# A change to a kernel

A Trainium2 kernel in raw Bass. Each change is traced through the code before it is run; then its result is given, and at the end why.

## The inputs

From the reference program:

~~~python
kernel_name = 'mk_gps_d1_gnn_r8_3b8bc5'
~~~

The reference program's inputs, by name, type and shape:

~~~text
x: float32 [1250, 512]
src: int32 [20000]
dst: int32 [20000]
edge_type_2: int32 [20000]
L0_gnn_basis1: float32 [30, 512, 512]
L0_gnn_att1: float32 [2, 30]
L0_gnn_gate_w1: float32 [2, 512, 1]
L0_gnn_root1: float32 [512, 512]
L0_gnn_bias1: float32 [512]
L0_gnn_basis2: float32 [30, 512, 512]
L0_gnn_att2: float32 [2, 30]
L0_gnn_gate_w2: float32 [2, 512, 1]
L0_gnn_root2: float32 [512, 512]
L0_gnn_bias2: float32 [512]
L0_mix_ln1_g: float32 [2, 512]
L0_mix_ln1_b: float32 [2, 512]
L0_mix_ln2_g: float32 [2, 512]
L0_mix_ln2_b: float32 [2, 512]
L0_mix_Wq: float32 [2, 512, 512]
L0_mix_bq: float32 [2, 512]
L0_mix_Wk: float32 [2, 512, 512]
L0_mix_bk: float32 [2, 512]
L0_mix_Wv: float32 [2, 512, 512]
L0_mix_bv: float32 [2, 512]
L0_mix_Wo: float32 [2, 512, 512]
L0_mix_bo: float32 [2, 512]
L0_mix_proj: float32 [2, 256, 64]
L0_mix_W1: float32 [2, 512, 2048]
L0_mix_b1: float32 [2, 2048]
L0_mix_W2: float32 [2, 2048, 512]
L0_mix_b2: float32 [2, 512]
L0_ffn_Wq: float32 [512, 1024]
L0_ffn_bq: float32 [1024]
L0_ffn_keys: float32 [8, 2, 256, 64]
L0_ffn_w_down: float32 [65536, 512]
L0_ffn_w_up: float32 [65536, 512]
~~~

## The kernel

This version passes the check below. Parts that the changes do not touch are left out, as marked.

~~~python
from contextlib import ExitStack
import concourse.bass as bass
from concourse import mybir
F32 = mybir.dt.float32
I32 = mybir.dt.int32
U32 = mybir.dt.uint32
ALU = mybir.AluOpType
ACT = mybir.ActivationFunctionType
AX = mybir.AxisListType.X
ds = bass.ds
NODES, DIM, EDGES = 1250, 512, 20000
P = 125
TILES = NODES // P
PAIRS = TILES // 2
PT = 2 * P
KC = DIM // 128
BASES, RELS = 30, 2
HEADS, HD, FEATS = 8, 64, 256
HID = 4 * DIM
HC = HID // 128
HH = HC // 2
GROUPS = EDGES // P
CELLS = RELS * NODES * NODES
COLT = RELS * TILES
NORM = HD ** -0.25
EPS_K = 1e-4
# ... lines 27 to 36 stand in the diff
        def sb(name, shape, dt=F32):
            return ctx.enter_context(nc.sbuf_tensor(name, shape, dt))
        def sem(name):
            return ctx.enter_context(nc.semaphore(name))
# ... lines 41 to 44 left out
        xn_d = dram("xn_d", [NODES, DIM])
        res_d = dram("res_d", [NODES, DIM])
        adj_zero = adj[0:CELLS, :].rearrange("(z p f w) o -> z p f (w o)", z=5, p=P, f=4)
        adj_2d = adj[0:CELLS, :].rearrange("(k r) o -> k (r o)", r=NODES)
        def tok(ap):
            return ap.rearrange("(t p) d -> p t d", p=P)
        h = sb("h", [P, TILES, DIM])
        ident = sb("ident", [128, 128])
        ones = sb("ones", [HEADS, P])
# ... lines 54 to 60 left out
        big = sb("big", [128, 20480])
        qv = sb("qv", [128, 10200])
        stage = sb("stage", [128, 5120])
        ctx_flat = sb("ctx_flat", [128, 2 * HEADS * (HD + 1)])
        ctx_sb = ctx_flat[:, :].rearrange("p (u d) -> p u d", u=2 * HEADS)
        st6 = sb("st6", [P, TILES, 6])
        mv = sb("mv", [P, TILES, 2])
        rs = sb("rs", [P, 4, TILES])
        small = sb("small", [P, 408])
        psum = [ctx.enter_context(nc.psum_tensor(f"bank{i}", [128, 512], F32)) for i in range(8)]
        def view(region, at, shape, parts=128):
            n = 1
            for s in shape:
                n *= s
            v = region[0:parts, at:at + n]
            if len(shape) == 2:
                v = v.rearrange("p (a b) -> p a b", a=shape[0])
            if len(shape) == 3:
                v = v.rearrange("p (a b c) -> p a b c", a=shape[0], b=shape[1])
            return v
        c_g1, c_b1, c_g2, c_b2, c_bq, c_bk = (cols[:, 4 * i:4 * i + 4] for i in range(6))
        c_h1 = cols[:, 24:24 + HC]
# ... lines 83 to 85 left out
        b_2 = b_v
        zst = view(stage, 0, [2, DIM], P)
        y_t = view(stage, 1024, [KC, PT])
# ... lines 89 to 101 left out
        diag = small[:, 0:160].rearrange("p (t s h) -> p t s h", t=TILES, s=2)
# ... lines 103 to 110 left out
        w1_sb = view(big, 0, [KC, HID])
        w2_sb = view(big, 8192, [HC, DIM])
        act_t = view(big, 16384, [HH, PT])
        wrel = qv[:, 0:8192].rearrange("p (l r k) -> p l r k", l=2, r=2)
        zrel = view(big, 0, [COLT, DIM], P)
        xroot = view(big, 10240, [TILES, DIM], P)
        x1 = view(big, 15360, [TILES, DIM], P)
        wflat = wreg[:, :, :].rearrange("p a b -> p (a b)")
        slabs = [region[0:P, 0:5000].rearrange("p (s c r) -> p s c r", s=2, c=COLT) for region in (wflat, qv)]
        root_sb = wflat[:, 5120:7168].rearrange("p (k n) -> p k n", k=KC)
        gx = view(stage, 0, [2, DIM], P)
        gx_t = view(stage, 1024, [2, 4 * P])
        gate = small[:, 400:404].rearrange("p (j r) -> p j r", j=2)
        keybd = wflat[:, 4096:8192].rearrange("p (h n) -> p h n", h=PKH)
# ... lines 125 to 131 stand in the diff
        acc = view(qv, 1024, [DIM], P)
        xl_t = view(qv, 1536, [4 * P])
        pq_t = view(qv, 2048, [PKH, P])
        top_v = view(qv, 3072, [PKH, 2, TOPK], P)
        top_i = qv[0:P, 3200:3328].bitcast(U32).rearrange("p (h s k) -> p h s k", h=PKH, s=2)
        top_f = view(qv, 3328, [PKH, 2, TOPK], P)
        sums = view(qv, 3456, [PKH, TOPK * TOPK], P)
        best_v = view(qv, 3968, [PKH, TOPK], P)
        best_i = qv[0:P, 4032:4096].bitcast(U32).rearrange("p (h k) -> p h k", h=PKH)
        best_hi = qv[0:P, 4096:4160].bitcast(U32)
        best_lo = qv[0:P, 4160:4224].bitcast(U32)
        hi_f = view(qv, 4224, [PKH * TOPK], P)
        lo_f = view(qv, 4288, [PKH * TOPK], P)
        pick = view(qv, 4352, [PKH, TOPK, TOPK], P)
        pick_a = view(qv, 4864, [SLOTS], P)
        pick_b = view(qv, 4928, [SLOTS], P)
        slot_f = view(qv, 4992, [SLOTS], P)
        slots = qv[0:P, 5056:5120].bitcast(I32)
# ... lines 150 to 156 stand in the diff
        wts = view(qv, 5368, [RING], P)
        iota8 = view(qv, 5384, [TOPK], P)
        iota8_u = qv[0:P, 5392:5400].bitcast(I32)
        s_xin = sem("x_loaded")
        s_const = sem("constants_made")
        s_edge = sem("edges_loaded")
        s_cell = sem("cells_step")
        s_cellp = sem("cells_transposed")
        s_cellsb = sem("cells_t_copied")
        s_cellw = sem("cells_t_written")
        s_cellb = sem("cells_broadcast")
        s_code = sem("edge_code_made")
        s_idx = sem("edge_index_made")
        s_adjz = sem("adjacency_zeroed")
        s_stg = sem("group_index_staged")
        s_adj = sem("group_added")
        s_ln = sem("ln0_step")
        s_xnw = sem("xn_written")
        s_att = sem("att_loaded")
        block = ctx.enter_context(nc.Block())
        cellb = big[0:P, :].rearrange("p (c w) -> p c w", c=PAIRS)
        CHUNK = GROUPS // PAIRS
        e_raw = qv[0:P, 5000:5480].bitcast(I32).rearrange("p (s g) -> p s g", s=3)
        e_f = view(qv, 5480, [3, GROUPS], P)
        cell_ts = view(qv, 5960, [2, P])
        cell, code, flag, trash = (view(ctx_flat, 256 + GROUPS * n, [GROUPS], P) for n in range(4))
        wmask = view(ctx_flat, 256 + 4 * GROUPS, [P], P)
        zbuf = wflat[0:P, 6144:6144 + CELLS // (20 * P)]
        e_idx = sb("e_idx", [P, GROUPS], I32)
# ... lines 186 to 199 stand in the diff
            nc.vector.tensor_scalar(v, src, EPS_LN, None, ALU.add).then_inc(s, 1)
            dve.wait_ge(s, n + 1)
            nc.vector.tensor_scalar(yi, vi, -0.5, MAGIC, ALU.mult, ALU.add).then_inc(s, 1)
            n += 2
            for _ in range(4):
                dve.wait_ge(s, n)
                nc.vector.tensor_tensor(t, y, y, ALU.mult).then_inc(s, 1)
                dve.wait_ge(s, n + 1)
                nc.vector.tensor_tensor(t, t, v, ALU.mult).then_inc(s, 1)
                dve.wait_ge(s, n + 2)
                nc.vector.tensor_scalar(t, t, -0.5, 1.5, ALU.mult, ALU.add).then_inc(s, 1)
                dve.wait_ge(s, n + 3)
                nc.vector.tensor_tensor(y, y, t, ALU.mult).then_inc(s, 1)
# ... lines 213 to 216 left out
        def setup_pool():
            nc.gpsimd.memset(ident[:, :], 0.0).then_inc(s_const, 1)
# ... lines 219 to 234 left out
        def adjacency_pool(pool):
            pool.wait_ge(s_idx, 4)
            pool.wait_ge(s_adjz, 5 * 16)
            def add_group(g):
# ... lines 239 to 245 stand in the diff
            add_group(0)
            with pool.Fori(1, GROUPS) as g:
                pool.wait_ge(s_adj, g * 16)
                add_group(g)
        def setup_sp(sp):
            sp.dma_start(h[:, :, :], tok(a["x"])).then_inc(s_xin, 16)
# ... lines 252 to 262 left out
            sp.dma_start(tok(xn_d), h[:, :, :]).then_inc(s_xnw, 16)
# ... lines 264 to 313 left out
        ADDS = dict(w=13 * 16, pj=32, pjT=1, pjS=4, v1=1, stat=2 * TILES + RSQ, z=TILES, yT_pe=KC * PAIRS, yT=KC * PAIRS, q_pe=KC * PAIRS,
                    sq=2 * KC * PAIRS, k=KC * PAIRS, k_pe=KC * PAIRS, v_pe=TILES, v=TILES, dg_pe=PAIRS, dg=PAIRS,
                    kd_pe=4 * TILES, kmx=4 * TILES, kd=4 * TILES, gmx=5, gmx_pe=2, ksub=TILES, kx=TILES, kf=TILES, ctx_pe=TILES, cT=4, cT_pe=1, ctx=4,
                    qs=PAIRS, qd_pe=4 * TILES, qm=4 * TILES, qn=4 * TILES, qx=4 * TILES, qT_pe=4 * TILES, qT=4 * TILES, o_pe=TILES,
                    rd=2 * TILES, o=2 * TILES, oT_pe=TILES, oT=TILES, at_pe=TILES, hat=2 * TILES, mw=48, ln2=2 * TILES + RSQ,
                    z2=TILES, y2_pe=KC * PAIRS, y2=KC * PAIRS, f1_pe=HC * PAIRS, f1=HC * PAIRS, f2_pe=TILES, hf=2 * TILES)
# ... lines 320 to 327 left out
        def sq1(ap):
            return ap.rearrange("p a b -> p (a b)")
# ... lines 330 to 347 left out
        def bases_sp(sp, l=0):
# ... lines 349 to 454 left out
            def turn(i):
                pe.wait_ge(m["z"], l * ADDS["z"] + i * 2 + 2)
                pe.wait_ge(m["dg"], l * ADDS["dg"] + i + 1)
                for c in range(KC):
                    for j in range(2):
                        mm = nc.tensor.transpose(psum[c // 2][:, 256 * (c % 2) + P * j:256 * (c % 2) + P * j + P],
                                                 zst[:, j, 128 * c:128 * c + 128], ident[0:P, 0:P])
                    mm.then_inc(m["yT_pe"], 1)
# ... lines 463 to 510 left out
            def scale(i):
                for c in range(KC):
                    act.wait_ge(m["yT_pe"], l * ADDS["yT_pe"] + i * KC + 2 * (c // 2) + 2 + KC)
                    nc.scalar.activation(y_t[:, c, :], psum[c // 2][:, 256 * (c % 2):256 * (c % 2) + PT], ACT.Identity,
                                         bias=c_b1[:, c:c + 1], scale=c_g1[:, c:c + 1]).then_inc(m["yT"], 1)
# ... lines 516 to 627 left out
                def turn(j):
                    act.wait_ge(m["oT_pe"], l * ADDS["oT_pe"] + i * 2 + j + 1)
                    nc.scalar.activation(o_t[:, j, :], psum[2][:, 0:4 * P], ACT.Copy).then_inc(m["oT"], 1)
# ... lines 631 to 711 left out
        def norm2(dve, l, i):
            dve.wait_ge(m["y2_pe"], l * ADDS["y2_pe"] + i * KC + KC)
            for j in range(2):
                nc.vector.tensor_scalar(zst[:, j, :], sq1(h[:, ds(i * 2 + j, 1), :]), sq1(mv[:, ds(i * 2 + j, 1), 0:1]), rs[:, 3, ds(i * 2 + j, 1)],
                                        ALU.subtract, ALU.mult).then_inc(m["z2"], 1)
        def ffn_take(dve, l, i):
            for j in range(2):
                ht = sq1(h[:, ds(i * 2 + j, 1), :])
                dve.wait_ge(m["f2_pe"], l * ADDS["f2_pe"] + i * 2 + j + 1)
                nc.vector.tensor_tensor(ht, psum[5 + j][0:P, :], ht, ALU.add).then_inc(m["hf"], 1)
                dve.wait_ge(m["hf"], l * ADDS["hf"] + i * 4 + 2 * j + 3)
                nc.vector.tensor_tensor(ht, ht, b_2, ALU.add).then_inc(m["hf"], 1)
# ... lines 724 to 747 left out
        def ffn_turn_pe(pe, l, i):
            pe.wait_ge(m["z2"], l * ADDS["z2"] + i * 2 + 2)
            for c in range(KC):
                for j in range(2):
                    mm = nc.tensor.transpose(psum[c // 2][:, 256 * (c % 2) + P * j:256 * (c % 2) + P * j + P],
                                             zst[:, j, 128 * c:128 * c + 128], ident[0:P, 0:P])
                mm.then_inc(m["y2_pe"], 1)
        def ffn_body_pe(pe, l, i, between=None):
# ... lines 756 to 775 left out
        def mlp_start_pe(pe, l):
            pe.wait_ge(m["mw"], l * ADDS["mw"] + 48)
            pe.wait_ge(m["hat"], l * ADDS["hat"] + 2 + 2 * TILES)
        def mlp_pe(pe):
            mlp_start_pe(pe, 0)
            pe.sem_inc(m["f1"], 4)
            pe.sem_inc(m["hf"], 2)
# ... lines 783 to 786 left out
        def ffn_scale_act(act, l, i):
            for c in range(KC):
                act.wait_ge(m["y2_pe"], l * ADDS["y2_pe"] + i * KC + 2 * (c // 2) + 2 + KC)
                nc.scalar.activation(y_t[:, c, :], psum[c // 2][:, 256 * (c % 2):256 * (c % 2) + PT], ACT.Identity,
                                     bias=c_b2[:, c:c + 1], scale=c_g2[:, c:c + 1]).then_inc(m["y2"], 1)
        def ffn_gelu_act(act, l, i):
            for n in range(HC):
                act.wait_ge(m["f1_pe"], l * ADDS["f1_pe"] + i * HC + n + 1)
                nc.scalar.activation(act_t[:, n % HH, :], psum[F1_BANKS[n % 4]][:, 0:PT], ACT.Gelu, bias=c_h1[:, n:n + 1]).then_inc(m["f1"], 1)
# ... lines 796 to 886 left out
        def gcn_act(act, gl):
            g = g_sem[gl]
            act.sem_inc(g["gt"], 2)
            act.sem_inc(g["xT_pe"], 2)
            with act.Fori(0, PAIRS) as i:
# ... lines 892 to 894 left out
                for j in range(2):
# ... lines 896 to 898 left out
                    for r in range(RELS):
                        act.wait_ge(g["z_pe"], i * 6 + 3 * j + r + 1)
                        nc.scalar.activation(sq1(zrel[:, ds(i * 2 + (j + r * TILES), 1), :]), psum[2 + 3 * j + r][0:P, :], ACT.Identity,
                                             scale=gate[:, j, r:r + 1]).then_inc(g["z"], 1)
        def gcn_dve(dve, gl):
# ... lines 904 to 908 left out
            with dve.Fori(0, PAIRS) as i:
                if gl == 1:
                    dve.wait_ge(g["xT_pe"], i * 2 + 2)
                    nc.vector.tensor_copy(gx, x1[:, ds(i * 2, 2), :]).then_inc(g["x"], 1)
                for j in range(2):
                    dve.wait_ge(g["z_pe"], i * 6 + 3 * j + 3)
                    nc.vector.tensor_tensor(sq1(xroot[:, ds(i * 2 + j, 1), :]), psum[4 + 3 * j][0:P, :], b_g, ALU.add).then_inc(g["r"], 1)
            with dve.Fori(0, PAIRS) as i:
                if gl == 1:
                    dve.wait_ge(g["st"], i * 16 + 16)
                for j in range(2):
                    dve.wait_ge(g["agg"], i * 2 + j + 3)
                    t = i * 2 + j
                    dst = sq1(x1[:, ds(t, 1), :]) if gl == 0 else gx[:, j, :]
                    nc.vector.tensor_tensor(dst, psum[j][0:P, :], sq1(xroot[:, ds(t, 1), :]), ALU.add).then_inc(g["out"], 1)
                    dve.wait_ge(g["out"], i * 4 + 2 * j + 5)
                    if gl == 0:
                        nc.vector.tensor_scalar(dst, dst, 0.0, None, ALU.max).then_inc(g["out"], 1)
# ... lines 927 to 947 stand in the diff
                for hh in range(PKH):
                    sp.dma_start(keys_st[:, 2 * hh:2 * hh + 2, HALF * half:HALF * half + HALF],
                                 a["L0_ffn_keys"][hh, half].rearrange("(n p) d -> p n d", p=128)).then_inc(p_keys, 16)
            sp.dma_start(wqf, a["L0_ffn_Wq"].rearrange("(k p) n -> p k n", p=128)).then_inc(p_w, 16)
            sp.dma_start(c_bqf, a["L0_ffn_bq"].rearrange("(h p) -> p h", p=128), allow_slow_non_contiguous=True).then_inc(p_w, 16)
# ... lines 953 to 997 stand in the diff
            for u in range(2 * PKH):
# ... lines 999 to 1057 stand in the diff
            for s in range(2):
                for b in range(4):
# ... lines 1060 to 1210 stand in the diff
            mlp_loads_sp(sp, 0)
            bases_sp(sp)
            gcn_sp(sp, 0)
# ... lines 1214 to 1218 left out
        def _(pool):
# ... lines 1220 to 1223 left out
        def _(pe):
# ... lines 1225 to 1235 left out
        def _(act):
# ... lines 1237 to 1247 left out
        def _(dve):
# ... lines 1249 to 1259 left out
def kernel(**inputs):
    import numpy as np
    import concourse.bacc as bacc
# ... lines 1263 to 1268 stand in the diff
        aps[name] = nc.dram_tensor("in_" + name, v.shape, mybir.dt.from_np(v.dtype), kind="ExternalInput").ap()
    out = nc.dram_tensor("out", (NODES, DIM), F32, kind="ExternalOutput").ap()
    build(nc, aps, out)
    r = run_bass_kernel_spmd(nc, [arrays], core_ids=[0])
    return r.results[0]["out"]
~~~

## The check

Each version is built for the chip and then run in the instruction-level simulator with its race detector on. The run must end, and the outputs must be finite and agree with the reference within bounds. A version can fail by a data race, a semaphore race, a deadlock, NaN or inf, wrong values, a read of memory that it has not written, or a refusal by the build. The simulator fills memory that was never written with NaN and refuses most reads of bytes that still belong to an earlier tile.

## Change 1, to the kernel above

~~~diff
--- before.py
+++ after.py
@@ -27,10 +27,9 @@
 EPS_LN = 1e-5
 PKH, NKEYS, TOPK, HALF = 8, 256, 8, 64
 SLOTS = PKH * TOPK
-RING = 16
+RING = 8
 ROUNDS = SLOTS // RING
 DRING = 8
-HOLD = 8
 MAGIC = float(0x5F3759DF)
 def build(nc, a, out):
     with ExitStack() as ctx:
@@ -125,7 +124,8 @@
         wqf = wflat[:, 0:4096].rearrange("p (k n) -> p k n", k=KC)
         diags = view(stage, 2024, [DRING, P], P)
         res_p = view(stage, 3024, [2, DIM], P)
-        ring = [region[0:P, at + DIM * n:at + DIM * n + DIM] for region, at, count in ((qv, 5592, 9), (ctx_flat, 0, 2), (stage, 4048, 2), (big, 18384, 3))
+        ROW = 2 * DIM
+        ring = [region[0:P, at + ROW * n:at + ROW * n + ROW] for region, at, count in ((qv, 5592, 4), (ctx_flat, 0, 1), (stage, 4048, 1), (big, 18384, 2))
                 for n in range(count)]
         mvm = small[:, 0:4].rearrange("p (j s) -> p j s", j=2)
         xl = view(qv, 0, [2, DIM], P)
@@ -150,7 +150,7 @@
         probs = view(qv, 5120, [PKH, TOPK], P)
         prob_s = view(qv, 5184, [PKH], P)
         inner = view(qv, 5192, [SLOTS], P)
-        vals = view(qv, 5256, [SLOTS], P)
+        probs_odd = view(qv, 5256, [PKH, TOPK], P)
         idx_dn = qv[0:P, 5320:5336].bitcast(I32)
         idx_up = qv[0:P, 5336:5352].bitcast(I32)
         dots = view(qv, 5352, [RING], P)
@@ -186,14 +186,9 @@
         e_cnt = sb("e_cnt", [P, GROUPS])
         g_idx = sb("g_idx", [P, 1], I32)
         g_cnt = sb("g_cnt", [P, 1])
-        tick = sb("tick", [1, 12 + 2 + 4 * SLOTS // HOLD])
-        holds = [0, 0]
-        def hold_dve():
-            holds[0] = (holds[0] + 1) % 12
-            nc.vector.memset(tick[:, holds[0]:holds[0] + 1], 0.0)
-        def hold_pool():
-            holds[1] += 1
-            return nc.gpsimd.tensor_tensor(tick[:, 11 + holds[1]:12 + holds[1]], ones[0:1, 0:1], ones[0:1, 0:1], ALU.add)
+        tick = sb("tick", [1, 2])
+        def hold_pool(n):
+            return nc.gpsimd.tensor_tensor(tick[:, n:n + 1], ones[0:1, 0:1], ones[0:1, 0:1], ALU.add)
         def rsqrt(dve, s, n, src, c0, w, row=0):
             v, y, t = (rs[:, k, c0:c0 + w] for k in (1, row, 2))
             yi, vi = y.bitcast(I32), v.bitcast(I32)
@@ -239,7 +234,7 @@
                 nc.gpsimd.tensor_copy(g_idx[:, :], e_idx[:, ds(g, 1)]).then_inc(s_stg, 1)
                 nc.gpsimd.tensor_copy(g_cnt[:, :], e_cnt[:, ds(g, 1)]).then_inc(s_stg, 1)
                 pool.wait_ge(s_stg, g * 2 + 2)
-                hold_pool()
+                hold_pool(0 if isinstance(g, int) else 1)
                 nc.gpsimd.indirect_dma_start(
                     out=adj, out_offset=bass.IndirectOffsetOnAxis(ap=g_idx[:, :], axis=0), in_=g_cnt[:, :],
                     in_offset=None, bounds_check=CELLS + 127, oob_is_err=True, compute_op=ALU.add).then_inc(s_adj, 16)
@@ -927,21 +922,46 @@
                     else:
                         dve.wait_ge(g["xin"], i * 16 + 16)
                         nc.vector.tensor_tensor(dst, dst, xin[:, j, :], ALU.add).then_inc(g["out"], 1)
-        p_w, p_keys, p_keysT, p_keysS, p_res, p_h, p_ln, p_x, p_xT_pe, p_xT, p_q_pe, p_q, p_s_pe, p_top, p_exp, p_slots, p_vals, p_dn, p_up, p_diag, p_out = (
-            sem("mem_" + n) for n in ("weights keys keysT_pe keys_placed residual_in h ln x xT_pe xT q_pe q s_pe top exp slots vals dots_done "
-                                      "rows_added weights_placed taken").split())
+        p_w, p_keys, p_keysT, p_keysS, p_res, p_h, p_ln, p_x, p_xT_pe, p_xT, p_q_pe, p_q, p_s_pe, p_top, p_exp, p_slots, p_dot, p_diag, p_up, p_out = (
+            sem("mem_" + n) for n in ("weights keys keysT_pe keys_placed residual_in h ln x xT_pe xT q_pe q s_pe top exp slots dots_done "
+                                      "weights_placed rows_added taken").split())
+        f_z, f_y_pe, f_y, f_f1_pe, f_f1, f_f2_pe, f_h = (sem("ffn1_" + n) for n in "z y_pe y f1_pe f1 f2_pe h".split())
         s_row = [sem(f"mem_row_{n}") for n in range(RING)]
-        s_hold = sem("mem_holds")
         s_out = [sem(f"out_{j}") for j in range(2)]
         keys_st = view(qv, 5592, [2 * PKH, 128])
         slots_of = [slots, biasb[:, 1, 0:SLOTS].bitcast(I32)]
+        probs_of = [probs, probs_odd]
         acc_of = [acc, projbd[0:P, :]]
         QB = 4
-        EXP_AT = 48
-        TAKE_AT = 40
         LN3 = 4 + RSQ
-        def landed(t, j, n):
-            return t * (16 * 2 * ROUNDS) + 16 * (j * 2 * ROUNDS + n // RING + 1)
+        F_BANKS = (2, 1)
+        HALVES = 2 * PAIRS
+        TURN_AT = 1
+        QUERY_AT = [2 + hh for hh in range(PKH)]
+        SCORE_AT = [10 + 3 * hh for hh in range(PKH)]
+        TAIL_AT = 35
+        EXP_AT = 42
+        PIECES = 1 + 2 * HH + 2 * HH
+        HALF_AT = [11 + (k * 43) // PIECES for k in range(PIECES)]
+        FINISH_AT = 56
+        NORM_AT = 4
+        TAKE_AT = 3
+        def landed(t, s):
+            return 16 * (t * ROUNDS + s // RING + 1)
+        def half_of(t):
+            return t + 3 if t + 3 < HALVES else None
+        def pieces(g):
+            out = [("turn", 0)]
+            for n in range(3):
+                out += [("f1a", n), ("f1b", n)]
+            for k in range(HH):
+                out.append(("f2", k, 0))
+                if k + 3 < HH:
+                    out.append(("f1a", k + 3))
+                out.append(("f2", k, 1))
+                if k + 3 < HH:
+                    out.append(("f1b", k + 3))
+            return out
         def mem_sp(sp):
             sp.wait_ge(m["gmx"], ADDS["gmx"] + 5)
             for half in range(2):
@@ -953,45 +973,26 @@
             sp.wait_ge(m["hat"], ADDS["hat"] + 2 + 2 * TILES)
             sp.wait_ge(g_sem[1]["st"], 16 + 16 * PAIRS)
             sp.dma_start(res_p, tok(res_d)[:, 0:2, :]).then_inc(p_res, 16)
-            def store(i, j):
-                sp.wait_ge(p_out, i * 2 + (j + 2))
-                sp.dma_start(tok(out)[:, ds(i * 2 + j, 1), :], acc_of[j].unsqueeze(1)).then_inc(s_out[j], 16)
-            with sp.Fori(0, PAIRS - 1) as i:
-                sp.wait_ge(p_h, i * 2 + 2)
-                sp.dma_start(res_p, tok(res_d)[:, ds(i * 2 + 2, 2), :]).then_inc(p_res, 16)
-                store(i, 0)
-                store(i, 1)
-            store(PAIRS - 1, 0)
-            store(PAIRS - 1, 1)
+            for t in range(TILES):
+                if t % 2 == 0 and t + 2 < TILES:
+                    sp.wait_ge(p_h, t + 2)
+                    sp.dma_start(res_p, tok(res_d)[:, t + 2:t + 4, :]).then_inc(p_res, 16)
+                sp.wait_ge(p_out, t + 1)
+                sp.dma_start(tok(out)[:, t:t + 1, :], acc_of[t % 2].unsqueeze(1)).then_inc(s_out[t % 2], 16)
             for j in range(2):
-                sp.wait_ge(s_out[j], 16 + 16 * PAIRS)
+                sp.wait_ge(s_out[j], 16 * PAIRS)
         def mem_pool(pool):
             pool.wait_ge(m["hat"], ADDS["hat"] + 2 + 2 * TILES)
             for s in range(2):
                 nc.gpsimd.memset(keybd[64 * s:64 * s + 64, :, NKEYS * (1 - s):NKEYS * (2 - s)], 0.0).then_inc(p_keysS, 1)
-            pool.sem_inc(p_up, RING)
-            pool.sem_inc(s_hold, 1)
-            pool.sem_inc(p_diag, 1)
-            def tile(i, j):
-                if j == 0:
-                    pool.wait_ge(s_hold, i * (4 * SLOTS // HOLD) + 1)
-                pool.wait_ge(p_slots, i * 2 + (j + 1))
-                for n in range(2 * SLOTS):
-                    s = n % SLOTS
-                    if s % HOLD == 0:
-                        if (s < RING) == (n < SLOTS):
-                            pool.wait_ge(p_up, i * (2 * SLOTS) + (j * SLOTS + s + HOLD))
-                        elif n < SLOTS:
-                            pool.wait_ge(p_dn, i * (2 * SLOTS) + (j * SLOTS + s - RING + HOLD))
-                        else:
-                            pool.wait_ge(p_dn, i * (2 * SLOTS) + (j * SLOTS + SLOTS - RING + s + HOLD))
-                        hold_pool().then_inc(s_hold, 1)
+            for t in range(TILES):
+                pool.wait_ge(p_slots, t + 1)
+                for s in range(SLOTS):
+                    if t * SLOTS + s >= RING:
+                        pool.wait_ge(p_up, t * SLOTS + s - RING + 1)
                     nc.gpsimd.indirect_dma_start(
-                        out=ring[n % RING], out_offset=None, in_=a["L0_ffn_w_down" if n < SLOTS else "L0_ffn_w_up"],
-                        in_offset=bass.IndirectOffsetOnAxis(ap=slots_of[j][:, s:s + 1], axis=0)).then_inc(s_row[n % RING], 16)
-            with pool.Fori(0, PAIRS) as i:
-                tile(i, 0)
-                tile(i, 1)
+                        out=ring[s % RING], out_offset=None, in_=a["L0_ffn_rows"],
+                        in_offset=bass.IndirectOffsetOnAxis(ap=slots_of[t % 2][:, s:s + 1], axis=0)).then_inc(s_row[s % RING], 16)
         def mem_pe(pe):
             pe.wait_ge(p_keys, 16 * 2 * PKH)
             pe.wait_ge(m["hat"], ADDS["hat"] + 2 + 2 * TILES)
@@ -999,59 +1000,111 @@
                 mm = nc.tensor.transpose(psum[2 + u // 4][:, 128 * (u % 4):128 * (u % 4) + 128], keys_st[:, u, :], ident[:, :])
             mm.then_inc(p_keysT, 1)
             pe.wait_ge(p_keysS, 2 + 8)
-            mlp_start_pe(pe, 1)
-            ffn_turn_pe(pe, 1, 0)
-            ffn_body_pe(pe, 1, 0)
+            pe.wait_ge(m["mw"], ADDS["mw"] + 48)
             pe.wait_ge(p_w, 32)
-            pe.sem_inc(p_top, 4 * 4)
-            pe.sem_inc(p_out, 1)
-            def scores(t, j, hh):
-                pe.wait_ge(p_q, t * PKH + (j * PKH + hh + 1))
-                pe.wait_ge(p_top, t * TOPN + (j * TOPN + 4 * max(hh - 1, 0) + 16))
-                nc.tensor.matmul(psum[3 + hh % 2][0:P, :], pq_t[:, hh, :], keybd[:, hh, :], start=True, stop=True).then_inc(p_s_pe, 1)
-            def queries(b):
-                for hh in range(QB * b, QB * b + QB):
+            turned = [0]
+            asked = [0]
+            def front(t):
+                pe.wait_ge(p_x, t + 1)
+                if asked[0]:
+                    pe.wait_ge(p_q, asked[0])
+                if turned[0]:
+                    pe.wait_ge(f_y, KC * turned[0])
+                for k in range(KC):
+                    mm = nc.tensor.transpose(psum[0][:, P * k:P * k + P], xl[:, t % 2, 128 * k:128 * k + 128], ident[0:P, 0:P])
+                mm.then_inc(p_xT_pe, 1)
+                yield
+                pe.wait_ge(p_xT, t + 1)
+                for hh in range(PKH):
+                    if hh == QB and gelus[0]:
+                        pe.wait_ge(f_f1, gelus[0])
                     for k in range(KC):
-                        mm = nc.tensor.matmul(psum[1 + b][:, P * (hh % QB):P * (hh % QB) + P], wqf[:, k, 128 * hh:128 * hh + 128],
+                        mm = nc.tensor.matmul(psum[hh // QB][:, P * (hh % QB):P * (hh % QB) + P], wqf[:, k, 128 * hh:128 * hh + 128],
                                               xl_t[:, P * k:P * k + P], start=(k == 0), stop=(k == KC - 1), skip_group_check=True)
-                mm.then_inc(p_q_pe, 1)
-            def turn(t, j):
-                pe.wait_ge(p_x, t + (j + 1))
-                for k in range(KC):
-                    mm = nc.tensor.transpose(psum[0][:, P * k:P * k + P], xl[:, j % 2, 128 * k:128 * k + 128], ident[0:P, 0:P])
-                mm.then_inc(p_xT_pe, 1)
-                pe.wait_ge(p_xT, t + (j + 1))
-                queries(0)
-                queries(1)
-            def rows(t, j, first, n):
-                if first == 0:
-                    pe.wait_ge(p_out, t + (j + 1))
-                for s in range(first, first + n):
-                    pe.wait_ge(p_diag, t * SLOTS + (j * SLOTS + s + 2))
-                    pe.wait_ge(s_row[s % RING], landed(t, j, SLOTS + s))
-                    nc.tensor.matmul(psum[7][0:P, :], diags[:, s % DRING, :], ring[s % RING], start=(s == 0), stop=(s == SLOTS - 1),
-                                     skip_group_check=True).then_inc(p_up, 1)
-            def tile(t, j):
-                scores(t, j + 1, 0)
-                scores(t, j + 1, 1)
-                for hh in range(2, PKH):
-                    rows(t, j, 2 * hh - 4, 2)
-                    scores(t, j + 1, hh)
-                rows(t, j, 2 * PKH - 4, SLOTS - 2 * PKH + 4)
-            turn(0, 0)
-            for hh in range(PKH):
-                scores(0, 0, hh)
-            with pe.Fori(0, PAIRS - 1) as i:
-                turn(i * 2, 1)
-                pe.wait_ge(p_q, i * (2 * PKH) + 2 * PKH)
-                ffn_turn_pe(pe, 1, i + 1)
-                ffn_body_pe(pe, 1, i + 1)
-                tile(i * 2, 0)
-                turn(i * 2, 2)
-                tile(i * 2, 1)
-            turn(TILES - 2, 1)
-            tile(TILES - 2, 0)
-            rows(TILES - 1, 0, 0, SLOTS)
+                    if hh % QB == QB - 1:
+                        mm.then_inc(p_q_pe, 1)
+                    yield
+                asked[0] = PKH * (t + 1)
+                for hh in range(PKH):
+                    pe.wait_ge(p_q, t * PKH + hh + 1)
+                    if hh >= 2:
+                        pe.wait_ge(p_top, t * TOPN + 4 * (hh - 1))
+                    elif t:
+                        pe.wait_ge(p_top, (t - 1) * TOPN + 4 * (PKH - 1 + hh))
+                    nc.tensor.matmul(psum[3 + hh % 2][0:P, :], pq_t[:, hh, :], keybd[:, hh, :], start=True, stop=True).then_inc(p_s_pe, 1)
+                    yield
+            gelus = [0]
+            def half(g):
+                i, low = g // 2, HH * (g % 2)
+                for what in pieces(g):
+                    if what[0] == "turn":
+                        if g % 2 == 0:
+                            pe.wait_ge(f_z, 2 * i + 2)
+                            if asked[0]:
+                                pe.wait_ge(p_q, asked[0])
+                            if gelus[0]:
+                                pe.wait_ge(f_f1, gelus[0])
+                            for c in range(KC):
+                                for j in range(2):
+                                    mm = nc.tensor.transpose(psum[c // 2][:, 256 * (c % 2) + P * j:256 * (c % 2) + P * j + P],
+                                                             zst[:, j, 128 * c:128 * c + 128], ident[0:P, 0:P])
+                                mm.then_inc(f_y_pe, 1)
+                            turned[0] = i + 1
+                    elif what[0] in ("f1a", "f1b"):
+                        n = low + what[1]
+                        first = 0 if what[0] == "f1a" else 2
+                        if first == 0:
+                            pe.wait_ge(f_y, KC * (i + 1))
+                            if n % 2 == 1 and asked[0]:
+                                pe.wait_ge(p_q, asked[0])
+                            if HC * i + n >= 2:
+                                pe.wait_ge(f_f1, HC * i + n - 1)
+                        for k in range(first, first + 2):
+                            mm = nc.tensor.matmul(psum[F_BANKS[n % 2]][:, 0:PT], w1_sb[:, k, 128 * n:128 * n + 128], y_t[:, k, :],
+                                                  start=(k == 0), stop=(k == KC - 1))
+                        if first == 2:
+                            mm.then_inc(f_f1_pe, 1)
+                            gelus[0] = HC * i + n + 1
+                    else:
+                        k, j = low + what[1], what[2]
+                        if k == 0 and i:
+                            pe.wait_ge(f_h, 4 * (i - 1) + 2 * j + 1)
+                        pe.wait_ge(f_f1, HC * i + k + 1)
+                        mm = nc.tensor.matmul(psum[5 + j][0:P, :], act_t[:, k % HH, P * j:P * j + P], w2_sb[:, k, :],
+                                              start=(k == 0), stop=(k == HC - 1))
+                        if k == HC - 1:
+                            mm.then_inc(f_f2_pe, 1)
+                    yield
+            def row(t, s):
+                if s == 0 and t:
+                    pe.wait_ge(p_out, t)
+                pe.wait_ge(p_diag, t * SLOTS + s + 1)
+                nc.tensor.matmul(psum[7][0:P, :], diags[:, s % DRING, :], ring[s % RING][:, DIM:ROW], start=(s == 0), stop=(s == SLOTS - 1),
+                                 skip_group_check=True).then_inc(p_up, 1)
+            for _ in half(0):
+                pass
+            for _ in half(1):
+                pass
+            third = half(2)
+            for _ in range(6):
+                next(third)
+            for _ in front(0):
+                pass
+            for _ in third:
+                pass
+            for t in range(TILES):
+                ahead = front(t + 1) if t + 1 < TILES else iter(())
+                beside = half(half_of(t)) if half_of(t) else iter(())
+                for s in range(SLOTS):
+                    for _ in range((s == TURN_AT) + (s in QUERY_AT) + (s in SCORE_AT)):
+                        next(ahead, None)
+                    for _ in range(HALF_AT.count(s)):
+                        next(beside, None)
+                    row(t, s)
+                for _ in ahead:
+                    pass
+                for _ in beside:
+                    pass
         def mem_act(act):
             act.wait_ge(p_keysT, 1)
             act.wait_ge(p_w, 32)
@@ -1060,151 +1113,221 @@
                     rows = slice(64 * s, 64 * s + 64)
                     nc.scalar.activation(keybd[rows, 2 * b:2 * b + 2, NKEYS * s:NKEYS * s + NKEYS],
                                          psum[2 + b][rows, :].rearrange("p (h m) -> p h m", h=2), ACT.Copy).then_inc(p_keysS, 1)
-            ffn_scale_act(act, 1, 0)
-            ffn_gelu_act(act, 1, 0)
-            def turn(t, j):
-                act.wait_ge(p_xT_pe, t + (j + 1))
+            def scale(i):
+                for c in range(KC):
+                    act.wait_ge(f_y_pe, i * KC + 2 * (c // 2) + 2)
+                    nc.scalar.activation(y_t[:, c, :], psum[c // 2][:, 256 * (c % 2):256 * (c % 2) + PT], ACT.Identity,
+                                         bias=c_b2[:, c:c + 1], scale=c_g2[:, c:c + 1]).then_inc(f_y, 1)
+            def gelu(i, n):
+                act.wait_ge(f_f1_pe, HC * i + n + 1)
+                nc.scalar.activation(act_t[:, n % HH, :], psum[F_BANKS[n % 2]][:, 0:PT], ACT.Gelu, bias=c_h1[:, n:n + 1]).then_inc(f_f1, 1)
+            def half(g):
+                i, low = g // 2, HH * (g % 2)
+                for what in pieces(g):
+                    if what[0] == "turn" and g % 2 == 0:
+                        scale(i)
+                    if what[0] == "f1b":
+                        gelu(i, low + what[1])
+                    yield
+            def turned(t):
+                act.wait_ge(p_xT_pe, t + 1)
                 nc.scalar.activation(xl_t, psum[0][:, 0:4 * P], ACT.Copy).then_inc(p_xT, 1)
-                for hh in range(PKH):
-                    b = hh // QB
-                    if hh % QB == 0:
-                        act.wait_ge(p_q_pe, t * 2 + (2 * j + b + 1))
-                    nc.scalar.activation(pq_t[:, hh, :], psum[1 + b][:, P * (hh % QB):P * (hh % QB) + P], ACT.Identity,
+            def biased(t, b):
+                act.wait_ge(p_q_pe, 2 * t + b + 1)
+                for hh in range(QB * b, QB * b + QB):
+                    nc.scalar.activation(pq_t[:, hh, :], psum[b][:, P * (hh % QB):P * (hh % QB) + P], ACT.Identity,
                                          bias=c_bqf[:, hh:hh + 1]).then_inc(p_q, 1)
-            def exps(t, j):
-                act.wait_ge(p_exp, t * 2 + (2 * j + 1))
-                nc.scalar.activation(probs.rearrange("p h k -> p (h k)"), probs.rearrange("p h k -> p (h k)"), ACT.Exp).then_inc(p_exp, 1)
-            def place(t, j, first, n):
-                if first == 0:
-                    act.wait_ge(p_vals, t + (j + 1))
-                for s in range(first, first + n):
-                    act.wait_ge(p_up, t * SLOTS + (j * SLOTS + s - DRING + 1 + RING))
-                    nc.scalar.activation(diags[:, s % DRING, :], ident[0:P, 0:P], ACT.Copy, scale=vals[:, s:s + 1]).then_inc(p_diag, 1)
-            def tile(t, j):
-                place(t, j, 0, EXP_AT)
-                exps(t, j + 1)
-                place(t, j, EXP_AT, SLOTS - EXP_AT)
-            turn(0, 0)
-            exps(0, 0)
-            with act.Fori(0, PAIRS - 1) as i:
-                turn(i * 2, 1)
-                ffn_scale_act(act, 1, i + 1)
-                ffn_gelu_act(act, 1, i + 1)
-                tile(i * 2, 0)
-                turn(i * 2, 2)
-                tile(i * 2, 1)
-            turn(TILES - 2, 1)
-            tile(TILES - 2, 0)
-            place(TILES - 1, 0, 0, SLOTS)
-        def top_steps(dve, t, par, emit=True):
-            n = 16
-            def step(ins, sync=True):
-                nonlocal n
-                ins.then_inc(p_top, 1)
-                n += 1
-                if sync:
-                    dve.wait_ge(p_top, t * TOPN + n)
-                    hold_dve()
+            def exps(t):
+                act.wait_ge(p_exp, 2 * t + 1)
+                flat = probs_of[t % 2].rearrange("p h k -> p (h k)")
+                nc.scalar.activation(flat, flat, ACT.Exp).then_inc(p_exp, 1)
+            def diag(t, s):
+                act.wait_ge(p_dot, t * SLOTS + s + 1)
+                if t * SLOTS + s >= DRING:
+                    act.wait_ge(p_up, t * SLOTS + s - DRING + 1)
+                nc.scalar.activation(diags[:, s % DRING, :], ident[0:P, 0:P], ACT.Relu, scale=inner[:, s:s + 1]).then_inc(p_diag, 1)
+            for _ in half(0):
+                pass
+            for _ in half(1):
+                pass
+            third = half(2)
+            for _ in range(6):
+                next(third)
+            turned(0)
+            biased(0, 0)
+            biased(0, 1)
+            for _ in third:
+                pass
+            exps(0)
+            for t in range(TILES):
+                beside = half(half_of(t)) if half_of(t) else iter(())
+                for s in range(SLOTS):
+                    diag(t, s)
+                    if t + 1 < TILES:
+                        if s == TURN_AT:
+                            turned(t + 1)
+                        if s == QUERY_AT[QB - 1] + 1:
+                            biased(t + 1, 0)
+                        if s == QUERY_AT[PKH - 1] + 1:
+                            biased(t + 1, 1)
+                        if s == EXP_AT:
+                            exps(t + 1)
+                    for _ in range(HALF_AT.count(s)):
+                        next(beside, None)
+                for _ in beside:
+                    pass
+        TOPN = 4 * PKH + 2 + 2 * PKH + 4 + 6 + 1 + 3
+        def top(dve, t):
+            n = t * TOPN
+            prob = probs_of[t % 2]
             for hh in range(PKH):
-                dve.wait_ge(p_s_pe, t * PKH + (hh + 1))
-                hold_dve()
+                dve.wait_ge(p_s_pe, t * PKH + hh + 1)
                 for s in range(2):
-                    step(nc.vector.max(top_v[:, hh, s, :], psum[3 + hh % 2][0:P, NKEYS * s:NKEYS * s + NKEYS]), sync=(s == 1))
+                    nc.vector.max(top_v[:, hh, s, :], psum[3 + hh % 2][0:P, NKEYS * s:NKEYS * s + NKEYS]).then_inc(p_top, 1)
+                n += 2
+                yield
                 for s in range(2):
-                    step(nc.vector.max_index(top_i[:, hh, s, :], top_v[:, hh, s, :], psum[3 + hh % 2][0:P, NKEYS * s:NKEYS * s + NKEYS]), sync=False)
-            dve.wait_ge(p_top, t * TOPN + n)
-            step(nc.vector.tensor_copy(top_f, top_i), sync=False)
-            step(nc.vector.tensor_tensor(sums.rearrange("p h (i j) -> p h i j", i=TOPK), top_v[:, :, 0, :].unsqueeze(3).to_broadcast([P, PKH, TOPK, TOPK]),
-                                         top_v[:, :, 1, :].unsqueeze(2).to_broadcast([P, PKH, TOPK, TOPK]), ALU.add))
+                    dve.wait_ge(p_top, n)
+                    nc.vector.max_index(top_i[:, hh, s, :], top_v[:, hh, s, :], psum[3 + hh % 2][0:P, NKEYS * s:NKEYS * s + NKEYS]).then_inc(p_top, 1)
+                    yield
+                n += 2
+            dve.wait_ge(p_top, n)
+            nc.vector.tensor_copy(top_f, top_i).then_inc(p_top, 1)
+            nc.vector.tensor_tensor(sums.rearrange("p h (i j) -> p h i j", i=TOPK), top_v[:, :, 0, :].unsqueeze(3).to_broadcast([P, PKH, TOPK, TOPK]),
+                                    top_v[:, :, 1, :].unsqueeze(2).to_broadcast([P, PKH, TOPK, TOPK]), ALU.add).then_inc(p_top, 1)
+            n += 2
+            yield
             for hh in range(PKH):
-                step(nc.vector.max(best_v[:, hh, :], sums[:, hh, :]), sync=(hh == PKH - 1))
+                dve.wait_ge(p_top, n)
+                nc.vector.max(best_v[:, hh, :], sums[:, hh, :]).then_inc(p_top, 1)
+                if hh % 2:
+                    yield
+            n += PKH
+            dve.wait_ge(p_top, n)
+            nc.vector.tensor_tensor(prob, best_v, best_v[:, :, 0:1].to_broadcast([P, PKH, TOPK]), ALU.subtract).then_inc(p_exp, 1)
             for hh in range(PKH):
-                step(nc.vector.max_index(best_i[:, hh, :], best_v[:, hh, :], sums[:, hh, :]), sync=(hh == PKH - 1))
+                nc.vector.max_index(best_i[:, hh, :], best_v[:, hh, :], sums[:, hh, :]).then_inc(p_top, 1)
+                if hh % 2:
+                    yield
+            n += PKH
             bi = best_i.rearrange("p h k -> p (h k)")
-            step(nc.vector.tensor_scalar(best_hi, bi, 3, None, ALU.logical_shift_right), sync=False)
-            step(nc.vector.tensor_scalar(best_lo, bi, 7, None, ALU.bitwise_and))
-            step(nc.vector.tensor_copy(hi_f, best_hi), sync=False)
-            step(nc.vector.tensor_copy(lo_f, best_lo))
+            dve.wait_ge(p_top, n)
+            nc.vector.tensor_scalar(best_hi, bi, 3, None, ALU.logical_shift_right).then_inc(p_top, 1)
+            nc.vector.tensor_scalar(best_lo, bi, 7, None, ALU.bitwise_and).then_inc(p_top, 1)
+            n += 2
+            dve.wait_ge(p_top, n)
+            nc.vector.tensor_copy(hi_f, best_hi).then_inc(p_top, 1)
+            nc.vector.tensor_copy(lo_f, best_lo).then_inc(p_top, 1)
+            n += 2
+            yield
             for s, (where, got) in enumerate(((hi_f, pick_a), (lo_f, pick_b))):
-                step(nc.vector.tensor_tensor(pick.rearrange("p h k j -> p (h k) j"), where.unsqueeze(2).to_broadcast([P, SLOTS, TOPK]),
-                                             iota8.unsqueeze(1).to_broadcast([P, SLOTS, TOPK]), ALU.is_equal))
-                step(nc.vector.tensor_tensor(pick, pick, top_f[:, :, s, :].unsqueeze(2).to_broadcast([P, PKH, TOPK, TOPK]), ALU.mult))
-                step(nc.vector.tensor_reduce(got, pick.rearrange("p h k j -> p (h k) j"), AX, ALU.add))
-            step(nc.vector.scalar_tensor_tensor(slot_f, pick_a, float(NKEYS), pick_b, ALU.mult, ALU.add))
-            nc.vector.tensor_copy(slots_of[par], slot_f).then_inc(p_slots, 1)
-            nc.vector.tensor_tensor(probs, best_v, best_v[:, :, 0:1].to_broadcast([P, PKH, TOPK]), ALU.subtract).then_inc(p_exp, 1)
-            dve.wait_ge(p_exp, t * 2 + 2)
-            step(nc.vector.tensor_reduce(prob_s, probs, AX, ALU.add))
-            step(nc.vector.reciprocal(prob_s, prob_s))
-            step(nc.vector.tensor_tensor(probs, probs, prob_s.unsqueeze(2).to_broadcast([P, PKH, TOPK]), ALU.mult))
-        TOPN = 4 * PKH + 2 + 2 * PKH + 4 + 6 + 1 + 3
+                dve.wait_ge(p_top, n)
+                nc.vector.tensor_tensor(pick.rearrange("p h k j -> p (h k) j"), where.unsqueeze(2).to_broadcast([P, SLOTS, TOPK]),
+                                        iota8.unsqueeze(1).to_broadcast([P, SLOTS, TOPK]), ALU.is_equal).then_inc(p_top, 1)
+                yield
+                dve.wait_ge(p_top, n + 1)
+                nc.vector.tensor_tensor(pick, pick, top_f[:, :, s, :].unsqueeze(2).to_broadcast([P, PKH, TOPK, TOPK]), ALU.mult).then_inc(p_top, 1)
+                yield
+                dve.wait_ge(p_top, n + 2)
+                nc.vector.tensor_reduce(got, pick.rearrange("p h k j -> p (h k) j"), AX, ALU.add).then_inc(p_top, 1)
+                n += 3
+                yield
+            dve.wait_ge(p_top, n)
+            nc.vector.scalar_tensor_tensor(slot_f, pick_a, float(NKEYS), pick_b, ALU.mult, ALU.add).then_inc(p_top, 1)
+            n += 1
+            dve.wait_ge(p_top, n)
+            nc.vector.tensor_copy(slots_of[t % 2], slot_f).then_inc(p_slots, 1)
+            yield
+            dve.wait_ge(p_exp, 2 * t + 2)
+            nc.vector.tensor_reduce(prob_s, prob, AX, ALU.add).then_inc(p_top, 1)
+            dve.wait_ge(p_top, n + 1)
+            nc.vector.reciprocal(prob_s, prob_s).then_inc(p_top, 1)
+            dve.wait_ge(p_top, n + 2)
+            nc.vector.tensor_tensor(prob, prob, prob_s.unsqueeze(2).to_broadcast([P, PKH, TOPK]), ALU.mult).then_inc(p_top, 1)
+            n += 3
+            dve.wait_ge(p_top, n)
+            yield
         def mem_dve(dve):
             dve.wait_ge(m["hat"], ADDS["hat"] + 2 + 2 * TILES)
             ln2_dve(dve, 1)
+            def normed(i):
+                if i:
+                    dve.wait_ge(f_y_pe, i * KC)
+                for j in range(2):
+                    t = 2 * i + j
+                    nc.vector.tensor_scalar(zst[:, j, :], h[:, t, :], mv[:, t, 0:1], rs[:, 3, t:t + 1], ALU.subtract, ALU.mult).then_inc(f_z, 1)
             def finish(i):
-                ffn_take(dve, 1, i)
-                dve.wait_ge(p_res, i * 16 + 16)
-                dve.wait_ge(m["hf"], ADDS["hf"] + i * 4 + 6)
-                for j in range(2):
-                    ht = sq1(h[:, ds(i * 2 + j, 1), :])
-                    nc.vector.tensor_tensor(ht, ht, res_p[:, j, :], ALU.add).then_inc(p_h, 1)
-                dve.wait_ge(p_h, i * 2 + 2)
-                hold_dve()
-                for j in range(2):
-                    nc.vector.bn_stats(st6[:, j, :], sq1(h[:, ds(i * 2 + j, 1), :])).then_inc(p_ln, 1)
+                for j in range(2):
+                    t = 2 * i + j
+                    dve.wait_ge(f_f2_pe, t + 1)
+                    nc.vector.tensor_tensor(h[:, t, :], psum[5 + j][0:P, :], h[:, t, :], ALU.add).then_inc(f_h, 1)
+                    yield
+                    dve.wait_ge(f_h, 2 * t + 1)
+                    nc.vector.tensor_tensor(h[:, t, :], h[:, t, :], b_2, ALU.add).then_inc(f_h, 1)
+                    yield
+                    dve.wait_ge(p_res, 16 * i + 16)
+                    dve.wait_ge(f_h, 2 * t + 2)
+                    nc.vector.tensor_tensor(h[:, t, :], h[:, t, :], res_p[:, j, :], ALU.add).then_inc(p_h, 1)
+                    yield
+                    dve.wait_ge(p_h, t + 1)
+                    nc.vector.bn_stats(st6[:, j, :], h[:, t, :]).then_inc(p_ln, 1)
+                    yield
                 dve.wait_ge(p_ln, i * LN3 + 2)
-                hold_dve()
                 for j in range(2):
                     nc.vector.bn_aggr(mvm[:, j, :], st6[:, j, :]).then_inc(p_ln, 1)
                 dve.wait_ge(p_ln, i * LN3 + 4)
                 rsqrt(dve, p_ln, i * LN3 + 4, mvm[:, :, 1], 0, 2)
                 dve.wait_ge(p_ln, i * LN3 + LN3)
-            def norm3(t, j):
-                nc.vector.tensor_scalar(xl[:, j, :], sq1(h[:, ds(t, 1), :]), mvm[:, j, 0:1], rs[:, 0, j:j + 1], ALU.subtract, ALU.mult).then_inc(p_x, 1)
-            def dots(i, j, first=0, n=SLOTS):
-                for s in range(first, first + n):
-                    dve.wait_ge(s_row[s % RING], landed(i * 2, j, s))
-                    nc.vector.tensor_tensor_reduce(out=ring[s % RING], in0=ring[s % RING], in1=xl[:, j, :], scale=1.0, scalar=0.0,
-                                                   op0=ALU.mult, op1=ALU.add, accum_out=inner[:, s:s + 1]).then_inc(p_dn, 1)
-            def weigh(i, j):
-                dve.wait_ge(p_dn, i * (2 * SLOTS) + ((j + 1) * SLOTS))
-                dve.wait_ge(p_diag, i * (2 * SLOTS) + (j * SLOTS + 1))
-                nc.vector.scalar_tensor_tensor(vals, inner, 0.0, probs.rearrange("p h k -> p (h k)"), ALU.max, ALU.mult).then_inc(p_vals, 1)
-            def take(i, j):
-                dve.wait_ge(s_out[j], i * 16 + 16)
-                dve.wait_ge(p_up, i * (2 * SLOTS) + (RING + (j + 1) * SLOTS))
-                nc.vector.tensor_tensor(acc_of[j], psum[7][0:P, :], sq1(h[:, ds(i * 2 + j, 1), :]), ALU.add).then_inc(p_out, 1)
+                yield
+            def norm3(t):
+                if t >= 2:
+                    dve.wait_ge(p_xT_pe, t - 1)
+                nc.vector.tensor_scalar(xl[:, t % 2, :], h[:, t, :], mvm[:, t % 2, 0:1], rs[:, 0, t % 2:t % 2 + 1], ALU.subtract, ALU.mult).then_inc(p_x, 1)
+            def dot(t, s):
+                dve.wait_ge(s_row[s % RING], landed(t, s))
+                if s == 0:
+                    dve.wait_ge(p_x, t + 1)
+                nc.vector.scalar_tensor_tensor(ring[s % RING][:, 0:DIM], ring[s % RING][:, 0:DIM],
+                                               probs_of[t % 2].rearrange("p h k -> p (h k)")[:, s:s + 1], xl[:, t % 2, :],
+                                               ALU.mult, ALU.mult, accum_out=inner[:, s:s + 1]).then_inc(p_dot, 1)
+            def take(t):
+                if t >= 2:
+                    dve.wait_ge(s_out[t % 2], 16 * (t // 2))
+                dve.wait_ge(p_up, (t + 1) * SLOTS)
+                nc.vector.tensor_tensor(acc_of[t % 2], psum[7][0:P, :], h[:, t, :], ALU.add).then_inc(p_out, 1)
             for n in range(TOPK):
                 nc.vector.memset(iota8[:, n:n + 1], float(n)).then_inc(m["ln2"], 1)
             dve.wait_ge(m["ln2"], ADDS["ln2"] + LN2 + TOPK)
-            dve.sem_inc(s_out[0], 16)
-            dve.sem_inc(s_out[1], 16)
-            norm2(dve, 1, 0)
-            finish(0)
-            norm3(0, 0)
-            top_steps(dve, 0, 0)
-            with dve.Fori(0, PAIRS - 1) as i:
-                norm3(i * 2 + 1, 1)
-                norm2(dve, 1, i + 1)
-                dots(i, 0)
-                weigh(i, 0)
-                top_steps(dve, i * 2 + 1, 1)
-                take(i, 0)
-                dots(i, 1, 0, TAKE_AT)
-                finish(i + 1)
-                norm3(i * 2 + 2, 0)
-                dots(i, 1, TAKE_AT, SLOTS - TAKE_AT)
-                weigh(i, 1)
-                top_steps(dve, i * 2 + 2, 0)
-                take(i, 1)
-            norm3(TILES - 1, 1)
-            dots(PAIRS - 1, 0)
-            weigh(PAIRS - 1, 0)
-            top_steps(dve, TILES - 1, 1)
-            take(PAIRS - 1, 0)
-            dots(PAIRS - 1, 1)
-            weigh(PAIRS - 1, 1)
-            take(PAIRS - 1, 1)
+            normed(0)
+            normed(1)
+            for _ in finish(0):
+                pass
+            norm3(0)
+            for _ in top(dve, 0):
+                pass
+            for t in range(TILES):
+                ahead = top(dve, t + 1) if t + 1 < TILES else iter(())
+                after = finish(t // 2 + 1) if t % 2 == 0 and t + 2 < TILES else iter(())
+                if t + 1 < TILES:
+                    norm3(t + 1)
+                for s in range(SLOTS):
+                    dot(t, s)
+                    if s == TAKE_AT and t:
+                        take(t - 1)
+                    if s == NORM_AT and t % 2 == 1 and half_of(t):
+                        normed(half_of(t) // 2)
+                    if SCORE_AT[0] < s < TAIL_AT:
+                        next(ahead, None)
+                    if s >= TAIL_AT:
+                        next(ahead, None)
+                        next(ahead, None)
+                    if s >= FINISH_AT:
+                        next(after, None)
+                for _ in ahead:
+                    pass
+                for _ in after:
+                    pass
+            take(TILES - 1)
         @block.sync
         def _(sp):
             setup_sp(sp)
@@ -1263,6 +1386,7 @@
     from concourse.bass_utils import run_bass_kernel_spmd
     nc = bacc.Bacc("TRN2", target_bir_lowering=False, num_devices=1)
     arrays, aps = {}, {}
+    inputs["L0_ffn_rows"] = np.concatenate([inputs.pop("L0_ffn_w_down"), inputs.pop("L0_ffn_w_up")], axis=1)
     for name, value in inputs.items():
         v = np.ascontiguousarray(value)
         arrays["in_" + name] = v
~~~

### Trace

1. Hunks, in order.
- Constants: RING 16→8, so ROUNDS = 8; HOLD removed.
- `ring`: 8 slots of 1024 floats in qv, ctx_flat, stage, big.
- `vals` replaced by `probs_odd`.
- `tick` shrinks to [1,2]; `hold_dve` removed; `hold_pool(n)` writes cell n.
- `add_group`: cell 0 for g = 0, cell 1 inside `Fori`.
- New semaphores p_dot and f_*; p_vals, p_dn, s_hold and the seed increments removed; schedule constants; `pieces`.
- `mem_sp`, `mem_pool`: unrolled, one gather per slot from `L0_ffn_rows`.
- `mem_pe`: `front`, `half`, `row` interleaved; queries in banks 0/1, FFN1 in 2/1, scores 3/4, FFN2 5/6, rows 7.
- `mem_act`: `scale`, `gelu`, `turned`, `biased`, `exps`, `diag`.
- `top` and `mem_dve`: generators; `dot` uses `scalar_tensor_tensor` with `accum_out`.
- Host: the two tables are concatenated.

2. Ring bounds. qv 5592+4096 = 9688 ≤ 10200. ctx_flat 1024 ≤ 1040. stage 4048+1024 = 5072 ≤ 5120, and `res_p` ends at 4048. big 18384+2048 = 20432 ≤ 20480, and `act_t` ends at 16384+2000 = 18384. `probs_odd` spans 5256..5320 and is first written by the subtract in `top(1)`. All in range.

3. `tick`. Each trip rewrites cell 1, as the single traced loop cell did before. Between trips stand `pool.wait_ge(s_adj, g * 16)` and `pool.wait_ge(s_stg, g * 2 + 2)`, the latter on copies issued after the previous write. No new pair of accesses arises.

4. Schedule numbers. PIECES = 33; `pieces` yields 1+6+16+10 = 33, in agreement. HALF_AT[k] = 11 + 43k//33: 11, 12, 13, 14, 16, 17, 18, …, 52. QUERY_AT = 2..9, SCORE_AT = 10, 13, …, 31. `front` yields 1+8+8 = 17, one per call. `top` yields 24 in the head loop, then 1+4+4+1+6+1+1 = 18; p_top increments total 32+2+8+8+4+6+1+3 = 64 = TOPN.

5. Ring loop. Gather (t,s) waits `p_up >= t*64+s-7`, which is row g−8, the last reader of that slot; that row waited p_diag, whose `diag` waited p_dot. `landed(0,0)` = 16, `landed(0,8)` = 32, `landed(9,63)` = 16·80, matching 80 gathers per slot with one in flight. `diag` waits row g−8 before reusing `diags`. `inner[:, s]` rewritten by dot(t+1,s) follows a gather that waited on a row later than diag(t,s). `slots_of[t%2]` is rewritten in `top(t+2)` after every dot of tile t. Since probs ≥ 0, relu(p·dot) = p·relu(dot).

6. Prologue. `normed(1)` waits f_y_pe ≥ 4 from half(0)'s turn. `finish(0)` waits f_f2_pe 1 and 2 from half(1). half(2)'s six pieces are turn, f1a0, f1b0, f1a1, f1b1, f1a2. Is the open group f1a2 destroyed by `front(0)`? n = 2 uses `F_BANKS[0]` = bank 2; `front` writes 0, 1, 3, 4, so it survives. Bank 1 at `hh == QB` waits `f_f1 >= gelus[0]` = 18, gelu(1,1). Bank 0 waits f_y ≥ 8. f2(0,j) waits f_h ≥ 1 or 3, the bank 5/6 reads of `finish(0)`. Act order is scale(1), two gelus, `turned`, `biased`, remainder, `exps(0)`; the remainder needs PE past `front(0)`, whose scores need only DVE head-loop counts, not p_exp. No cycle.

7. Deadlock in the steady state, scores. DVE call k of `top` follows dot(t,10+k); head hh starts at call 3hh+1, after dot 11+3hh, and needs PE's score at 10+3hh. That score (hh ≥ 2) waits `4*(hh-1)`, head hh−2, finished at call 3hh−3, after dot 7+3hh. That dot needs row 3hh−1, earlier on PE. Dot 12+3hh is not needed by PE before the score. Free.

8. Deadlock at exp. Call 24 falls at s = 34; s = 35.. makes two calls each. The p_exp increment is call 30 (s = 37); the wait `p_exp >= 2t+2` is call 42 (s = 43), after dot 43. Act runs `exps` after diag 42, which needs dot 42 and row 34. Met. p_slots comes at call 41, long before pool needs it.

9. `take`. row(t,0) waits p_out ≥ t; `take(t-1)` follows dot(t,3), whose gather needs row (t−1,59), and itself waits all rows of t−1. PE's s = 0 holds nothing ahead of the row. `take(2)` waits s_out[0] ≥ 16, SP's store 0, which follows a wait p_h ≥ 2 already met. At t = 2 SP waits p_h ≥ 4 from `finish(1)` in tile 0. Final counts are 80 = 16·PAIRS.

10. FFN halves. Tile 0 runs half 3, closing pair 1 by s = 52; `finish(1)` starts at 56. Tile 1: `normed(2)` at s = 4, turn at s = 11 waiting f_z ≥ 6, p_q ≥ `asked` = 24 (set at s = 10) and f_f1 ≥ 32. Act issues `biased(2,1)` after diag 10, before `scale` at 11. `act_t[:, k]` is rewritten by gelu n+8 only after a later matmul's increment, and the Trainium skill (TensorE: Matmul & The Clock Gate) states matmuls complete in program order. Bank reuse waits `f_f1 >= HC*i+n-1`, gelu n−2. Odd n waits p_q for bank 1. The last half, 9, runs in tile 6 with `finish(4)`.

11. `pq_t` and `xl_t`. `biased(t+1)` follows p_q_pe, later on PE than the scores of t. `turned(t+1)` follows a transpose later than the queries of t. Bank 0's transpose waits p_q and f_y.

12. `xl`. `norm3(t+1)` overwrites the half read by dots of t−1. Does anything order that on DVE? No p_dot wait stands there directly. For t−1 = 0: the calls of `top(1)` end at s = 43; `finish(1)` waits on f_h, p_h, p_ln from instructions issued after the last dot. For t−1 = 1, odd, there is no `finish`: after s = 43 come only dots, then `norm3(3)` waits `p_xT_pe >= 2`, an old transpose. DVE's best knowledge is s_row for dot(1,63), implying row 55, hence dot 55. Dots 56..63 read `xl[:, 1]`, but `norm3(t+1)` at the start of tile t = 2 writes xl[:, 1], for tile 3: the same half. Nothing waited on covers dots 56..63 of tile 1. Correction on parity: at the start of tile 2 the previous tile is 1, which reads xl[:, 1], and `norm3(3)` writes xl[:, 3%2 = 1]; tile 2 reads xl[:, 0]. The parity stands, so this write-after-read rests on DVE's queue alone.

13. Is that queue order enough? The Trainium skill (PSUM — Partial Sum Buffer) states VectorE's queue is strict FIFO; VectorE: DVE Perf Modes measures unsynchronised read-after-write as unsafe and does not say so for write-after-read. The old code had `take(i, 1)` waiting p_up for all rows ahead of `norm3`; that wait now comes at s = 3, after the write. The passing code never had this pair unguarded, so the cover is lost.

14. Other DVE neighbours. `finish(i+1)` rewrites `mvm` and `rs` after `norm3(t+1)`; `dot(t+…,0)` waits only p_x ≥ t+1, but later p_top waits cover it. `probs_of[1]` is rewritten at s = 37 of tile 2, after s_row waits covering tile 1. Whether `scalar_tensor_tensor` accepts `accum_out` is not shown.

15. Weighing. No deadlock, bound or value fault was found. One unordered pair remains: `norm3(3)` writing `xl[:, 1, :]` against dot(1,56..63), recurring at tiles 4, 6, 8. It is present on every schedule as a missing semaphore edge, though on one FIFO engine. A data race is forecast, with a pass as the alternative if same-engine write-after-read counts as ordered.

Verdict before the run: it fails with a data race (chance of passing: 42 in 100).

### Result

The version failed with a data race.

~~~text
RaceCondition: Single-core race (core 0)
WRITE(qv) without proper synchronization with prior op READ(qv) which is DVE instruction #1603, but this WRITE is only synchronized with DVE instructions through #1595.
Prior Instruction I-14114 : DVE TensorScalarPtr wait:S[mem_row_7]>=256 out=[dt.float32@big_set+19408:[[20480, 125], [1, 512]], dt.float32@qv_set+5255:[[10200, 125], [1, 1]]] in=[dt.float32@big_set+19408:[[20480, 125], [1, 512]], dt.float32@qv_set+5319:[[10200, 125], [1, 1]], dt.float32@qv_set+512:[[10200, 125], [1, 512]]] op0=AluOpType.mult reverse0=False op1=AluOpType.mult reverse1=False apply_transpose=False is_tensor_scalar_addr=False is_scalar_tensor_tensor=True is_tensor_tensor_scan=False negate_second_output=False  update:S[mem_dots_done]++1
Current Instruction I-14116 : DVE TensorScalarPtr wait:S[mem_xT_pe]>=2 out=[dt.float32@qv_set+512:[[10200, 125], [1, 512]]] in=[dt.float32@h_set+1536:[[5120, 125], [1, 512]], dt.float32@small_set+2:[[408, 125], [1, 1]], dt.float32@rs_set+1:[[40, 125], [1, 1]]] op0=AluOpType.subtract reverse0=False op1=AluOpType.mult reverse1=False apply_transpose=False is_tensor_scalar_addr=False is_scalar_tensor_tensor=False is_tensor_tensor_scan=False negate_second_output=False  update:S[mem_x]++1
~~~

## Trying a fix

Step 12 found this. The WRITE at `qv_set+512` is `norm3(3)`, with `mem_xT_pe` at 2; the prior READ is `dot(1, 63)`, with `mem_row_7` at 256. DVE is covered through #1595, not #1603. The repair must wait on `p_dot` for every dot of tile t-2.

~~~diff
--- before.py
+++ after.py
@@ -1283,4 +1283,5 @@
                 if t >= 2:
                     dve.wait_ge(p_xT_pe, t - 1)
+                    dve.wait_ge(p_dot, (t - 1) * SLOTS)
                 nc.vector.tensor_scalar(xl[:, t % 2, :], h[:, t, :], mvm[:, t % 2, 0:1], rs[:, 0, t % 2:t % 2 + 1], ALU.subtract, ALU.mult).then_inc(p_x, 1)
             def dot(t, s):
~~~

For t = 3 the new wait asks `p_dot` for 128, which is all dots of tiles 0 and 1, so both reads and writes through #1603 are covered. The same line serves t = 2 to 9. Each counted dot is earlier on DVE and its gather does not need `norm3(t)`, so no cycle arises. The remaining risk is a fault in later tiles, such as bank reuse or final values, that this race hid; recounting the waits found none. Chance of passing: 85 in 100.

The patched version passed the check.

The run confirms that the one added wait removes the reported race, and no later fault shows; the patched version was not run on a chip. The patch cures the fault: `p_dot` is the completion count of the dots that read the half. It adds only that `norm3` is held until the last dots have completed, and for t = 2, 4, 6 and 8 the `p_ln` waits of `finish` already gave that cover. The wait did not have to be on `p_dot`: a wait at the same place on `p_up` for every row of tile t-2 would also order the write, since each row follows its dot through `p_diag`. The code shows no other place to mend.

## Why change 1 failed

The rule comes from the message: for the check, a VectorE write after a VectorE read of the same bytes needs a wait that covers the read or an explicit drain between the two, and queue order does not count. In the passing kernel, `weigh` waited `p_dn` for all dots of a tile, and `take` waited `p_up`, before `norm3` reused a half.

Harm on a chip is unsettled (not run): the Trainium skill (VectorE: DVE Perf Modes) measures same-engine read-after-write as unsafe, and that measurement is of another hazard than this write-after-read.

The trace in hindsight. Step 12 decided it. One detail of step 12 is false and changes nothing: in `finish(1)` the `f_h` and `p_h` waits are on instructions issued before dot 63 of tile 0, and only the `p_ln` waits are on ones issued after it. The result settles step 13's doubt for the checker: FIFO order on VectorE does not order a write after a read. It also settles step 14's doubt, since the build accepted `accum_out` on `scalar_tensor_tensor`. Step 13 named `take` as the lost guard; `weigh`'s wait on `p_dn` was the more direct one. Step 15 named no second fault, and the patched version passed. The repeats at tiles 4, 6 and 8 were not reported, and the repair covers them.

To carry over. When a raw Bass change removes a helper or moves a producer earlier in a double-buffered loop, list the waits that go with it and check that a wait ahead of each rewrite of a buffer half covers the completion of that half's last reader, directly or through a later instruction, also on the same engine. Check both parities, since incidental waits may cover only one.
